# Decoder layer: causal attention, cross-attention and a 4-bit-quantized gated MLP

A Trainium2 kernel in Tile, and a series of changes to it. Each change is traced through the code, then its result is given.

The kernel keeps eight residual tiles `xr` in SBUF and walks 64 attention steps, one per pair of head group and batch row. In each step `att_s` forms masked scores and softmax, `att_t` transposes the probabilities, `att_v` applies them to V, and `att_o` projects and adds into `xr`; `proj_q`, `proj_k` and `proj_v` prepare the next unit of four steps in between. Each fp32 matmul operand is split into a high and a low F32R part, so TensorE multiplies in two or three passes; ScalarE and VectorE evacuate PSUM, and ScalarE and GpSimd split the weights. The last steps interleave cross-attention through pool `xa`, and the MLP then accumulates in PSUM with a rescaling by scale ratios between quantization groups. Tile derives all semaphores from the accesses, and the slot counts of the pools and PSUM banks decide how far work may run ahead.

## The inputs

The reference program's inputs, by name, type and shape:

~~~text
x: float32 [8, 128, 512]
ctx_4096: float32 [8, 128, 512]
L0_attn_w_q: float32 [512, 4096]
L0_attn_w_k: float32 [512, 1024]
L0_attn_w_v: float32 [512, 1024]
L0_attn_w_o: float32 [4096, 512]
L0_ffn_gate_qweight: int32 [64, 1376]
L0_ffn_gate_scales: float16 [4, 1376]
L0_ffn_gate_zeros: int32 [4, 172]
L0_ffn_up_qweight: int32 [64, 1376]
L0_ffn_up_scales: float16 [4, 1376]
L0_ffn_up_zeros: int32 [4, 172]
L0_ffn_down_qweight: int32 [172, 512]
L0_ffn_down_scales: float16 [11, 512]
L0_ffn_down_zeros: int32 [11, 64]
~~~

## The kernel

This version passes the check below.

~~~python
from contextlib import ExitStack
import concourse.bass as bass
import concourse.tile as tile
from concourse import mybir
from concourse.masks import make_identity
from concourse._compat import with_exitstack
F32 = mybir.dt.float32
F32R = mybir.dt.float32r
F16 = mybir.dt.float16
BF16 = mybir.dt.bfloat16
I32 = mybir.dt.int32
I8 = mybir.dt.int8
AF = mybir.ActivationFunctionType
ALU = mybir.AluOpType
PSUM = bass.MemoryType.PSUM
P = 128
B = 8
H = 512
KT = 4
NG = 8
GH = 4
NH = 32
HB = 4
TH = 512
INTER = 1376
NFT = 11
EPS = 1e-5
SCALE = 128 ** -0.5
BIG = 3.0e38
NEG = -1.0e37
TINY = 1.0e-20
NF_POOL = {"g": (0, 1, 2, 3, 4, 9, 10), "u": (0, 1, 2, 3, 4)}
@with_exitstack
def tile_decoder(
    ctx: ExitStack,
    tc: tile.TileContext,
    x: bass.AP,
    cx: bass.AP,
    wq: bass.AP,
    wk: bass.AP,
    wv: bass.AP,
    wo: bass.AP,
    gq: bass.AP,
    gs: bass.AP,
    gz: bass.AP,
    uq: bass.AP,
    us: bass.AP,
    uz: bass.AP,
    dq: bass.AP,
    dsc: bass.AP,
    dz: bass.AP,
    out: bass.AP,
):
    nc = tc.nc
    def pool(name, bufs=1, **kw):
        return tc.alloc_tile_pool(name=name, bufs=bufs, **kw)
    const = pool("const")
    xres = pool("xres")
    small = pool("small", 4)
    nqp = pool("nq")
    ident = const.tile([P, P], F32, name="ident")
    make_identity(nc, ident)
    mask = const.tile([P, P], F32, name="mask")
    nc.gpsimd.memset(mask, 0.0)
    nc.gpsimd.affine_select(
        mask, mask, [[-1, P]], ALU.is_ge, NEG, base=0, channel_multiplier=1
    )
    mhalf = const.tile([P, 1], F32, name="mhalf")
    nc.vector.memset(mhalf, -0.5)
    sh = const.tile([P, 1], I32, name="sh")
    nc.gpsimd.iota(sh, [[0, 1]], base=0, channel_multiplier=1)
    nc.vector.tensor_scalar(sh, sh, 7, 2, ALU.bitwise_and, ALU.logical_shift_left)
    xr = [xres.tile([P, H], F32, name=f"xr{b}", tag=f"xr{b}") for b in range(B)]
    def split(hi, lo, src, lo_eng=None):
        a = nc.scalar.copy(hi, src)
        b = (lo_eng or nc.vector).tensor_tensor(lo, src, hi.bitcast(F32), ALU.subtract)
        return a, b
    def issue_after(later, earlier):
        tc.add_manual_dep(
            later.ins,
            earlier.ins.name,
            mybir.DependencyInfo(mybir.DependencyClass.NoSync, mybir.DependencyReason.DATA),
            reason="pace",
        )
    def mm3(ps, parts, start=True, stop=True):
        n = len(parts)
        for i, (lh, ll, rh, rl) in enumerate(parts):
            nc.tensor.matmul(ps, lh, rh, start=start and i == 0, stop=False)
            nc.tensor.matmul(ps, lh, rl, start=False, stop=False)
            nc.tensor.matmul(ps, ll, rh, start=False, stop=stop and i == n - 1)
    def layernorm(dst, src):
        st = small.tile([P, 6], F32, name="st", tag="st")
        mv = small.tile([P, 2], F32, name="mv", tag="mv")
        first = nc.vector.bn_stats(st, src)
        nc.vector.bn_aggr(mv, st)
        rs = small.tile([P, 1], F32, name="rs", tag="rs")
        nc.vector.tensor_scalar(rs, mv[:, 1:2], EPS, None, ALU.add)
        rstd = small.tile([P, 1], F32, name="rstd", tag="rstd")
        power = nc.gpsimd.tensor_tensor(rstd, rs, mhalf, ALU.pow)
        last = nc.vector.tensor_scalar(
            dst, src, mv[:, 0:1], rstd, ALU.subtract, ALU.mult
        )
        return first, power, last
    psum = pool("psum", space=PSUM)
    BANKS = {"j": 2, "s": 2, "t": 1, "a": 1, "o": 2}
    def bank(tag, shape, name):
        return psum.tile(shape, F32, name=name, tag=tag, bufs=BANKS[tag])
    wop = pool("wo", 8)
    work = pool("work", 2)
    vp = pool("v", 8)
    kp = pool("k", 2)
    qp = pool("q", 6)
    rawp = pool("raw", 3)
    hp = pool("hT", side="right")
    wqp = pool("wq", 5, side="right")
    wkp = pool("wk", 1, side="right")
    wvp = pool("wv", 1, side="right")
    deqp = pool("deq", 1, side="right")
    hT = [
        [hp.tile([P, KT, TH], F32R, name=f"hT{p}{h}", tag=f"hT{p}{h}") for h in range(2)]
        for p in "hl"
    ]
    def prep(wpool, shape, src, name, fetched=None):
        raw = fetched or fetch(shape, src)
        hi = wpool.tile(shape, F32R, name=name + "h", tag=name + "h")
        lo = wpool.tile(shape, F32R, name=name + "l", tag=name + "l")
        return (hi, lo), split(hi, lo, raw, nc.gpsimd)
    def fetch(shape, src):
        raw = rawp.tile(shape, F32, name="raw", tag="raw")
        nc.sync.dma_start(raw, src)
        return raw
    wq_t, wk_t, wv_t, wo_t = {}, {}, {}, {}
    q_t, k_t, v_t = {}, {}, {}
    def cols(w, h):
        return w[:, h * P : (h + 1) * P].rearrange("(kt p) d -> p kt d", p=P)
    def prep_wq(h, fetched=None):
        wq_t[h], ins = prep(wqp, [P, KT, P], cols(wq, h), "wq", fetched)
        return ins
    def prep_wk(g, fetched=None):
        wk_t[g], ins = prep(wkp, [P, KT, P], cols(wk, g), "wk", fetched)
        return ins
    def prep_wv(pr, i):
        wv_t[pr, i], _ = prep(
            wvp,
            [P, 2, 2 * P],
            wv[i * 2 * P : (i + 1) * 2 * P, pr * 2 * P : (pr + 1) * 2 * P].rearrange(
                "(kt p) d -> p kt d", p=P
            ),
            f"wv{i}",
        )
    def prep_wo(h):
        wo_t[h], _ = prep(wop, [P, H], wo[h * P : (h + 1) * P, :], "wo")
    def transpose4(src, tag):
        ps = bank(tag, [P, KT, P], "ps_x")
        for k in range(KT):
            nc.tensor.transpose(ps[:, k, :], src[:, k * P : (k + 1) * P], ident)
        return ps
    def load_h(b, tag="s"):
        half, bb = divmod(b, HB)
        h1 = work.tile([P, H], F32, name="h1", tag=tag)
        ln = layernorm(h1, xr[b])
        ps = transpose4(h1, "o")
        cs = slice(bb * P, (bb + 1) * P)
        return ln + split(hT[0][half][:, :, cs], hT[1][half][:, :, cs], ps)
    def proj(ps, w, half, cs):
        wh, wl = w
        mm3(
            ps,
            [
                (wh[:, k, :], wl[:, k, :], hT[0][half][:, k, cs], hT[1][half][:, k, cs])
                for k in range(KT)
            ],
        )
    def proj_q(g, half, j, pieces=(slice(0, TH),)):
        ps = bank("j", [P, TH], "ps_q")
        qh = qp.tile([P, TH], F32R, name="qh", tag="qh")
        ql = qp.tile([P, TH], F32R, name="ql", tag="ql")
        q_t[g, half, j] = qh, ql
        for cs in pieces:
            proj(ps[:, cs], wq_t[g * GH + j], half, cs)
            split(qh[:, cs], ql[:, cs], ps[:, cs])
            yield
    def proj_k(g, half, pieces=((0, HB),)):
        ps = bank("j", [P, HB, P], "ps_k")
        k2 = kp.tile([P, HB, 2, P], F32R, name="k2", tag="k2")
        k_t[g, half] = k2
        for b0, b1 in pieces:
            cs = slice(b0 * P, b1 * P)
            proj(ps[:, b0:b1, :].rearrange("p b t -> p (b t)"), wk_t[g], half, cs)
            split(k2[:, b0:b1, 0, :], k2[:, b0:b1, 1, :], ps[:, b0:b1, :])
            yield
    def proj_v(pr, b):
        half, bb = divmod(b, HB)
        cs = slice(bb * P, (bb + 1) * P)
        ps = bank("j", [P, 2 * P], "ps_v")
        parts = []
        for k in range(KT):
            wh, wl = wv_t[pr, k // 2]
            parts.append(
                (
                    hT[0][half][:, k, cs],
                    hT[1][half][:, k, cs],
                    wh[:, k % 2, :],
                    wl[:, k % 2, :],
                )
            )
        mm3(ps, parts)
        vh = vp.tile([P, 2 * P], F32R, name="vh", tag="vh")
        vl = vp.tile([P, 2 * P], F32R, name="vl", tag="vl")
        split(vh, vl, ps)
        v_t[pr, b] = vh, vl
    def softmax_rows(s, psums, nheads, masked, mul_eng):
        negm = small.tile([P, nheads], F32, name="negm", tag="negm")
        sums = small.tile([P, nheads], F32, name="sums", tag="sums")
        rec = small.tile([P, nheads], F32, name="rec", tag="rec")
        j = 0
        for ps in psums:
            n = ps.shape[1]
            if masked:
                nc.vector.tensor_tensor(
                    s[:, j : j + n, :],
                    ps[:, :, P : 2 * P],
                    mask.unsqueeze(1).to_broadcast([P, n, P]),
                    ALU.add,
                )
            else:
                nc.scalar.copy(s[:, j : j + n, :], ps[:, :, P : 2 * P])
            for i in range(n):
                nc.vector.tensor_tensor_reduce(
                    s[:, j + i, :],
                    ps[:, i, 0:P],
                    s[:, j + i, :],
                    -SCALE,
                    BIG,
                    ALU.add,
                    ALU.min,
                    negm[:, j + i : j + i + 1],
                )
            j += n
        for i in range(nheads):
            nc.scalar.activation(
                s[:, i, :],
                s[:, i, :],
                AF.Exp,
                bias=negm[:, i : i + 1],
                scale=-1.0,
                accum_out=sums[:, i : i + 1],
            )
        nc.vector.reciprocal(rec, sums)
        mul_eng.tensor_tensor(
            s, s, rec.unsqueeze(2).to_broadcast([P, nheads, P]), ALU.mult
        )
    def run(gen):
        for _ in gen:
            pass
    st_p = {}
    st_t = {}
    st_a = {}
    def att_s(g, b):
        half, bb = divmod(b, HB)
        k2 = k_t[g, half]
        cs = slice(bb * P, (bb + 1) * P)
        pss = []
        for jp in range(2):
            ps = bank("s", [P, 2, 2 * P], "ps_sc")
            for i in range(2):
                qh, ql = q_t[g, half, 2 * jp + i]
                rhs = k2[:, bb, :, :].rearrange("p a t -> p (a t)")
                nc.tensor.matmul(ps[:, i, :], qh[:, cs], rhs, start=True, stop=False)
                nc.tensor.matmul(ps[:, i, :], ql[:, cs], rhs, start=False, stop=True)
            pss.append(ps)
        s = work.tile([P, GH, P], F32, name="s", tag="s")
        softmax_rows(s, pss, GH, True, nc.gpsimd)
        st_p[g, b] = s
    def att_t(g, b):
        pr = st_p.pop((g, b))
        ps = bank("t", [P, GH, P], "ps_pt")
        for j in range(GH):
            nc.tensor.transpose(ps[:, j, :], pr[:, j, :], ident)
        th = work.tile([P, GH * P], F32R, name="th", tag="th")
        tl = work.tile([P, GH * P], F32R, name="tl", tag="tl")
        split(th, tl, ps.rearrange("p a t -> p (a t)"))
        st_t[g, b] = th, tl
    def att_v(g, b):
        th, tl = st_t.pop((g, b))
        vh, vl = v_t[g // 2, b]
        cs = slice((g % 2) * P, (g % 2 + 1) * P)
        ps = bank("a", [P, GH * P], "ps_at")
        mm3(ps, [(vh[:, cs], vl[:, cs], th, tl)])
        ah = work.tile([P, GH * P], F32R, name="ah", tag="ah")
        al = work.tile([P, GH * P], F32R, name="al", tag="al")
        split(ah, al, ps)
        st_a[g, b] = ah, al
    def att_o(g, b):
        ah, al = st_a.pop((g, b))
        ps = bank("o", [P, H], "ps_o")
        parts = []
        for j in range(GH):
            wh, wl = wo_t[g * GH + j]
            js = slice(j * P, (j + 1) * P)
            parts.append((ah[:, js], al[:, js], wh, wl))
        mm3(ps, parts)
        return nc.vector.tensor_tensor(xr[b], ps, xr[b], ALU.add)
    n8 = {
        "g": nqp.tile([P, KT, INTER], I8, name="n8g"),
        "u": nqp.tile([P, KT, INTER], I8, name="n8u"),
        "d": nqp.tile([P, NFT, H], I8, name="n8d"),
    }
    quant = {
        "g": (gq, gz, gs, KT, INTER),
        "u": (uq, uz, us, KT, INTER),
        "d": (dq, dz, dsc, NFT, H),
    }
    sT = {}
    rT = {}
    def col_scales(m, after):
        _, _, src, ngr, n = quant[m]
        nt = (n + P - 1) // P
        sT[m] = nqp.tile([P, nt, ngr], F32, name="sT" + m)
        nc.gpsimd.memset(sT[m], 1.0)
        ps = bank("j", [P, nt, ngr], "ps_st")
        for c0 in range(0, n, H):
            cw = min(n - c0, H)
            s16 = deqp.tile([P, 2 * H], F16, name="s16", tag="qr", bufs=2)
            nc.sync.dma_start(s16[:ngr, :cw], src[:, c0 : c0 + cw])
            s32 = deqp.tile([P, H], F32, name="s32", tag="qr", bufs=2)
            issue_after(nc.vector.tensor_copy(s32[:ngr, :cw], s16[:ngr, :cw]), after)
            for k in range(0, cw, P):
                w = min(P, cw - k)
                nc.tensor.transpose(
                    ps[:w, (c0 + k) // P, :], s32[:ngr, k : k + w], ident[:ngr, :ngr]
                )
        full = n // P
        nc.scalar.copy(sT[m][:, :full, :], ps[:, :full, :])
        if full < nt:
            w = n - full * P
            nc.scalar.copy(sT[m][:w, full, :], ps[:w, full, :])
        rT[m] = nqp.tile([P, nt, ngr], F32, name="rT" + m)
        nc.vector.tensor_scalar(rT[m], sT[m], 0.0, TINY, ALU.is_equal, ALU.mult)
        nc.vector.tensor_tensor(sT[m], sT[m], rT[m], ALU.add)
        nc.vector.reciprocal(rT[m], sT[m])
        nc.vector.tensor_tensor(
            rT[m][:, :, : ngr - 1], sT[m][:, :, : ngr - 1], rT[m][:, :, 1:], ALU.mult
        )
    def dequant(m, g, c0, c1, after):
        qsrc, zsrc, _, _, _ = quant[m]
        n = c1 - c0
        rows = min(16, qsrc.shape[0] - g * 16)
        p = rows * 8
        qr = deqp.tile([P, H], I32, name="qr", tag="qr", bufs=2)
        nc.sync.dma_start(
            qr[:p, :n],
            qsrc[g * 16 : g * 16 + rows, c0:c1]
            .rearrange("r n -> r () n")
            .to_broadcast([rows, 8, n]),
        )
        zw = deqp.tile([P, H // 8], I32, name="zw", tag="zw", bufs=2)
        nc.sync.dma_start(
            zw[:p, : n // 8],
            zsrc[g : g + 1, c0 // 8 : c1 // 8].to_broadcast([p, n // 8]),
        )
        zi = deqp.tile([P, H // 8, 8], I32, name="zi", tag="zi", bufs=1)
        for e in range(8):
            ins = nc.vector.tensor_scalar(
                zi[:p, : n // 8, e],
                zw[:p, : n // 8],
                4 * e,
                15,
                ALU.logical_shift_right,
                ALU.bitwise_and,
            )
            issue_after(ins, after)
        qi = deqp.tile([P, H], I32, name="qi", tag="qi", bufs=1)
        nc.vector.tensor_scalar(
            qi[:p, :n], qr[:p, :n], sh[:p], 15, ALU.logical_shift_right, ALU.bitwise_and
        )
        nc.vector.scalar_tensor_tensor(
            n8[m][:p, g, c0:c1],
            qi[:p, :n],
            -1.0,
            zi[:p, : n // 8, :].rearrange("p a e -> p (a e)"),
            ALU.add,
            ALU.subtract,
        )
    chunks = []
    for m in "gud":
        _, _, _, ngr, n = quant[m]
        for g in range(ngr):
            for c0 in range(0, n, H):
                chunks.append((m, g, c0, min(n, c0 + H)))
    def load_x(b):
        nc.sync.dma_start(xr[b], x[b])
    load_x(0)
    load_x(1)
    raw_k = fetch([P, KT, P], cols(wk, 0))
    load_x(2)
    load_x(3)
    raw_q = fetch([P, KT, P], cols(wq, 0))
    kgen = proj_k(0, 0, ((0, 2), (2, 4)))
    qgen = proj_q(0, 0, 0, (slice(0, 2 * P), slice(2 * P, 4 * P)))
    ln0 = load_h(0, "s")
    ln1 = load_h(1, "th")
    prep_wk(0, raw_k)
    next(kgen)
    ln2 = load_h(2, "ah")
    ln3 = load_h(3, "tl")
    issue_after(ln2[0], ln1[2])
    issue_after(ln2[2], ln1[4])
    issue_after(ln3[2], ln1[4])
    hi, lo = prep_wq(0, raw_q)
    issue_after(hi, ln1[3])
    issue_after(lo, ln3[1])
    next(qgen)
    next(kgen)
    next(qgen)
    warm = const.tile([P, TH], BF16, name="warm")
    nc.vector.memset(warm, 0.0)
    ps = bank("a", [P, TH], "ps_w")
    for _ in range(12):
        nc.tensor.matmul(ps, warm[:, :P], warm, start=True, stop=True)
    for j in range(1, GH):
        prep_wq(j)
    prep_wv(0, 0)
    prep_wv(0, 1)
    for j in range(1, GH):
        run(proj_q(0, 0, j))
    for b in range(HB, B):
        load_x(b)
    for b in range(HB):
        proj_v(0, b)
    for b in range(HB, B):
        ln = load_h(b)
        issue_after(ln[0], ln3[4])
    for j in range(GH):
        prep_wo(j)
    fl = {}
    xt = {"x": "j", "s": "j", "o": "j"}
    def x0(b):
        c = xa.tile([P, H], F32, name="c", tag="c")
        nc.sync.dma_start(c, cx[b])
        ch = xa.tile([P, H], F32R, name="ch", tag="ch")
        cl = xa.tile([P, H], F32R, name="cl", tag="cl")
        split(ch, cl, c, nc.gpsimd)
        psc = transpose4(c, xt["x"])
        c2 = xa.tile([P, KT, 2, P], F32R, name="c2", tag="c2", bufs=1)
        split(c2[:, :, 0, :], c2[:, :, 1, :], psc)
        fl["c", b] = ch, cl, c2
    def xA(b):
        h2 = xa.tile([P, H], F32, name="h2", tag="h", bufs=1)
        layernorm(h2, xr[b])
        psq = transpose4(h2, xt["x"])
        qh = xa.tile([P, KT, P], F32R, name="xqh", tag="xqh")
        ql = xa.tile([P, KT, P], F32R, name="xql", tag="xql", bufs=1)
        split(qh, ql, psq)
        fl["q", b] = qh, ql
    def xB(b):
        ch, cl, c2 = fl["c", b]
        qh, ql = fl.pop(("q", b))
        pss = bank(xt["s"], [P, 1, 2 * P], "ps_xs")
        for k in range(KT):
            rhs = c2[:, k, :, :].rearrange("p a t -> p (a t)")
            nc.tensor.matmul(pss[:, 0, :], qh[:, k, :], rhs, start=k == 0, stop=False)
            nc.tensor.matmul(pss[:, 0, :], ql[:, k, :], rhs, start=False, stop=k == KT - 1)
        s = xa.tile([P, 1, P], F32, name="xs", tag="xs")
        softmax_rows(s, [pss], 1, False, nc.vector)
        ph = xa.tile([P, P], F32R, name="xph", tag="xph")
        pl_ = xa.tile([P, P], F32R, name="xpl", tag="xpl")
        split(ph, pl_, s[:, 0, :])
        fl["p", b] = ph, pl_
    def xC(b):
        ch, cl, c2 = fl.pop(("c", b))
        ph, pl_ = fl.pop(("p", b))
        pso = bank(xt["o"], [P, H], "ps_xo")
        mm3(pso, [(ph, pl_, ch, cl)])
        nc.vector.tensor_tensor(xr[b], pso, xr[b], ALU.add)
    units = [(g, h) for g in range(NG - 2) for h in range(2)]
    units += [(NG - 2, 0), (NG - 1, 0), (NG - 2, 1), (NG - 1, 1)]
    steps = [(g, h * HB + bb) for g, h in units for bb in range(HB)]
    XATT = len(steps) - 2 * HB
    def projects_v(u):
        return u < len(units) and units[u][0] % 2 == 0
    free = [
        i for i in range(8, XATT) if not (projects_v(i // HB + 1) and i % HB in (1, 2))
    ]
    chunk_steps = free[: len(chunks)]
    assert len(chunk_steps) == len(chunks)
    x_steps = {
        1: lambda: (x0(0), xA(0)),
        2: lambda: (xB(0), x0(1), xA(1)),
        3: lambda: (xC(0), xB(1), x0(2), xA(2)),
        4: lambda: (xC(1), xB(2), x0(3), xA(3)),
        5: lambda: (xC(2), xB(3), h3_load(0), h3_load(1)),
        6: lambda: (xC(3), h3_load(2), x0(4)),
        7: lambda: (h3_load(3), xA(4)),
    }
    nf = {}
    def nf_load(m, t):
        w = min(P, INTER - t * P)
        if t < 5:
            nf[m, t] = wqp.tile(
                [P, KT, P], F32R, name="nf", tag={"g": "wqh", "u": "wql"}[m]
            )
        else:
            nf[m, t] = wop.tile(
                [P, KT, P], F32R, name="nf", tag={"g": "woh", "u": "wol"}[m]
            )
        eng = nc.gpsimd.tensor_copy if t in NF_POOL[m] else nc.scalar.copy
        eng(nf[m, t][:, :, :w], n8[m][:, :, t * P : t * P + w])
    h3 = {}
    def h3_load(b, tag="j"):
        half, bb = divmod(b, HB)
        if bb == 0:
            h3[half] = [
                hp.tile([P, KT, TH], F32R, name=f"h3{p}", tag=f"hT{p}{half}") for p in "hl"
            ]
        t = xa.tile([P, H], F32, name="h3", tag="h", bufs=1)
        layernorm(t, xr[b])
        ps = transpose4(t, tag)
        cs = slice(bb * P, (bb + 1) * P)
        split(h3[half][0][:, :, cs], h3[half][1][:, :, cs], ps)
    att_s(0, 0)
    prev = None
    for i, (g, b) in enumerate(steps):
        u, bb = divmod(i, HB)
        half = b // HB
        if i == XATT + 1:
            for pl in (deqp, wvp, wkp):
                pl.release()
            xa = pool("xa", 2, side="right", reuse_waits="tile")
        att_t(g, b)
        def proj_piece():
            if u + 1 == len(units):
                return
            ng, nhalf = units[u + 1]
            if bb == 0:
                run(proj_k(ng, nhalf))
            run(proj_q(ng, nhalf, bb))
            if projects_v(u + 1) and bb in (1, 2):
                for q in range(2):
                    proj_v(ng // 2, nhalf * HB + (bb - 1) * 2 + q)
        last = bb == HB - 1
        if i + 1 < len(steps) and not last:
            att_s(*steps[i + 1])
        if prev is not None:
            paced = att_o(*prev)
        att_v(g, b)
        proj_piece()
        if i + 1 < len(steps) and last:
            att_s(*steps[i + 1])
        if u + 2 < len(units) and units[u + 2][0] != units[u + 1][0]:
            prep_wq(units[u + 2][0] * GH + bb)
            if bb == 1:
                prep_wk(units[u + 2][0])
        if u + 1 < len(units) and units[u + 1][0] != g:
            prep_wo(units[u + 1][0] * GH + bb)
        if g % 2 == 0 and half == 1 and bb >= 2 and g // 2 + 1 < NG // 2:
            prep_wv(g // 2 + 1, bb - 2)
        if 3 <= i < 6:
            col_scales("gud"[i - 3], paced)
        if i in chunk_steps:
            dequant(*chunks[chunk_steps.index(i)], paced)
        if i - XATT in x_steps:
            x_steps[i - XATT]()
        for t in range(9):
            if i == XATT + (t + 1 if t < 5 else t - 1):
                nf_load("g", t)
                nf_load("u", t)
        prev = (g, b)
    att_o(*prev)
    for pl in (rawp, qp, kp, vp, work):
        pl.release()
    fw = pool("fw", reuse_waits="tile")
    fp = pool("fp", 2, reuse_waits="tile")
    ring = ["j", "s", "o"]
    count = [0, 0]
    class Chain:
        def __init__(self, rounds, w, ratios, parts, finish, act=None):
            self.rounds, self.w, self.ratios = rounds, w, ratios
            self.parts, self.finish, self.act = parts, finish, act
        def emit(self, r):
            if r == 0:
                count[0] += 1
                self.ps = bank(ring[count[0] % 3], [P, TH], "ps_c")
            ps = self.ps[: self.w]
            lh, rh, rl = self.parts(r)
            nc.tensor.matmul(ps, lh, rh, start=r == 0, stop=False, skip_group_check=r > 0)
            nc.tensor.matmul(ps, lh, rl, start=False, stop=True, skip_group_check=r > 0)
            if r == self.rounds - 1:
                self.finish(ps)
                return
            sc = self.ratios[: self.w, r : r + 1]
            count[1] += 1
            act = count[1] % 2 if self.act is None or r < 8 else self.act
            if act:
                nc.scalar.activation(ps, ps, AF.Copy, scale=sc)
            else:
                nc.vector.tensor_scalar(ps, ps, sc, None, ALU.mult)
    sg_t = {}
    it_t = {}
    def gate_up(half, t, m):
        w = min(P, INTER - t * P)
        def parts(g):
            hh, hl = h3[half]
            return nf[m, t][:, g, :w], hh[:, g, :], hl[:, g, :]
        def finish(ps):
            sc = sT[m][:w, t, KT - 1 : KT]
            if m == "g":
                sg = fp.tile([P, TH], F32, name="sg", tag="sg")
                nc.scalar.activation(sg[:w], ps, AF.Silu, scale=sc)
                sg_t[half, t] = sg
                return
            sg = sg_t.pop((half, t))
            pr = fp.tile([P, TH], F32, name="pr", tag="pr")
            nc.vector.scalar_tensor_tensor(pr[:w], ps, sc, sg[:w], ALU.mult, ALU.mult)
            ih = fw.tile([P, TH], F32R, name="ih", tag="ih", bufs=NFT)
            il = fw.tile([P, TH], F32R, name="il", tag="il", bufs=NFT)
            split(ih[:w], il[:w], pr[:w], nc.gpsimd if t % 2 or half == 0 else nc.vector)
            it_t[half, t] = ih, il
        return Chain(KT, w, rT[m][:, t, :], parts, finish)
    nd_t = {}
    def down_w(g):
        w = min(P, INTER - g * P)
        nd_t[g] = fw.tile([P, H], F32R, name="nfd", tag="nfd", bufs=NFT)
        for c in range(0, H, H // 2):
            cs = slice(c, c + H // 2)
            nc.gpsimd.tensor_copy(nd_t[g][:w, cs], n8["d"][:w, g, cs])
    def down(half, ct):
        cs = slice(ct * P, (ct + 1) * P)
        def parts(g):
            w = min(P, INTER - g * P)
            ih, il = it_t[half, g]
            return nd_t[g][:w, cs], ih[:w], il[:w]
        def finish(ps):
            o = late[0].tile([P, TH], F32, name="oT", tag="oT", bufs=4)
            sc = sT["d"][:, ct, NFT - 1 : NFT]
            if ct % 2:
                nc.scalar.activation(o, ps, AF.Copy, scale=sc)
            else:
                nc.vector.tensor_scalar(o, ps, sc, None, ALU.mult)
            pt = bank("ta"[ct % 2], [P, HB, P], "ps_f")
            for bb in range(HB):
                nc.tensor.transpose(pt[:, bb, :], o[:, bb * P : (bb + 1) * P], ident)
            o16 = late[0].tile([P, HB, P], F16, name="o16", tag="o16", bufs=2)
            nc.scalar.copy(o16, pt)
            ob = late[0].tile([P, HB, P], F32, name="ob", tag="ob", bufs=2)
            for bb in range(HB):
                b = half * HB + bb
                nc.vector.tensor_tensor(
                    ob[:, bb, :], xr[b][:, cs], o16[:, bb, :], ALU.add
                )
            nc.sync.dma_start(
                out[half * HB : (half + 1) * HB, :, cs].rearrange("b p c -> p b c"), ob
            )
        return Chain(NFT, P, rT["d"][:, ct, :], parts, finish, ct % 2 if half else None)
    xt.update(x="t", s="a", o="a")
    late = []
    def free_xa():
        xa.release()
        late.append(pool("late", side="right", reuse_waits="tile"))
    NC = 2 * NFT
    events = []
    D0, G1 = NC, NC + NFT
    D1 = G1 + NC
    for half, (gs_, ds_) in enumerate([(0, D0), (G1, D1)]):
        for c in range(NC):
            ch = gate_up(half, c // 2, "gu"[c % 2])
            for r in range(KT):
                events.append((gs_ + c + r, 1, c, lambda ch=ch, r=r: ch.emit(r)))
        for ct in range(KT):
            ch = down(half, ct)
            for r in range(NFT):
                st = ct * (0.5 if half else 1)
                events.append((ds_ + st + r, 1, NC + ct, lambda ch=ch, r=r: ch.emit(r)))
    xs = [
        lambda: (xB(4), x0(5), xA(5)),
        lambda: (xC(4), xB(5)),
        lambda: (x0(6), xA(6), h3_load(4, "t")),
        lambda: (xC(5), xB(6)),
        lambda: (x0(7), xA(7), h3_load(5, "t")),
        lambda: (xC(6), xB(7)),
        lambda: (xC(7), h3_load(6, "t")),
        lambda: h3_load(7, "t"),
        free_xa,
    ]
    for k, f in enumerate(xs):
        events.append((3 * k, 0, 1, f))
    for g in range(NFT):
        events.append((8 + g, 2, 0, lambda g=g: down_w(g)))
    for t in range(9, NFT):
        for k, m in enumerate("gu"):
            events.append((6 + 2 * (t - 9) + k, 2, 0, lambda m=m, t=t: nf_load(m, t)))
    for e in sorted(events, key=lambda e: e[:3]):
        e[3]()
    for pl in (late[0], wqp, hp, fp, fw, wop, psum, nqp, small, xres, const):
        pl.release()
_INS = [
    "x",
    "ctx_4096",
    "L0_attn_w_q",
    "L0_attn_w_k",
    "L0_attn_w_v",
    "L0_attn_w_o",
    "L0_ffn_gate_qweight",
    "L0_ffn_gate_scales",
    "L0_ffn_gate_zeros",
    "L0_ffn_up_qweight",
    "L0_ffn_up_scales",
    "L0_ffn_up_zeros",
    "L0_ffn_down_qweight",
    "L0_ffn_down_scales",
    "L0_ffn_down_zeros",
]
_OUTS = [((8, 128, 512), "float32")]
def kernel(**inputs):
    import numpy as _np
    import concourse.bacc as _bacc
    import concourse.tile as _tile
    from concourse import mybir as _mybir
    from concourse.bass_utils import run_bass_kernel_spmd as _run
    nc = _bacc.Bacc(
        "TRN2", target_bir_lowering=False, num_devices=1, dynamic_dma_scratch_size=1024
    )
    arrays, args = {}, []
    for name in _INS:
        a = _np.ascontiguousarray(inputs[name])
        arrays[f"in_{name}_dram"] = a
        args.append(
            nc.dram_tensor(
                f"in_{name}_dram", a.shape, _mybir.dt.from_np(a.dtype), kind="ExternalInput"
            ).ap()
        )
    for i, (shape, dtype) in enumerate(_OUTS):
        dt = _mybir.dt.from_np(_np.dtype(dtype))
        args.append(nc.dram_tensor(f"out_{i}_dram", shape, dt, kind="ExternalOutput").ap())
    with _tile.TileContext(nc, schedule_with_timeline_sim=True) as tc:
        tile_decoder(tc, *args)
    r = _run(nc, [arrays], core_ids=[0])
    got = tuple(r.results[0][f"out_{i}_dram"] for i in range(len(_OUTS)))
    return got[0]
~~~

## The check

Each version is built for the chip and then run in the instruction-level simulator with its race detector on. The run must end, and the outputs must be finite and agree with the reference within bounds. A version can fail by a data race (a PSUM bank conflict among them), a semaphore race, a deadlock, NaN or inf, wrong values, a read of memory that it has not written, or a refusal by the build. The simulator fills memory that was never written with NaN and refuses most reads of bytes that still belong to an earlier tile. Tile gives a tile its slot at its first write; tiles of one tag take their slots in the order in which the code first writes them, while other ready work may be reordered; a deadlock over slots is found when the kernel is built.

## Change 1, to the kernel above

~~~diff
--- before.py
+++ after.py
@@ -29,6 +29,7 @@
 BIG = 3.0e38
 NEG = -1.0e37
 TINY = 1.0e-20
+PSCALE = 2.0**15
 NF_POOL = {"g": (0, 1, 2, 3, 4, 9, 10), "u": (0, 1, 2, 3, 4)}
 @with_exitstack
 def tile_decoder(
@@ -109,7 +110,7 @@
     work = pool("work", 2)
     vp = pool("v", 8)
     kp = pool("k", 2)
-    qp = pool("q", 6)
+    qp = pool("q", 7)
     rawp = pool("raw", 3)
     hp = pool("hT", side="right")
     wqp = pool("wq", 5, side="right")
@@ -271,15 +272,22 @@
             pss.append(ps)
         s = work.tile([P, GH, P], F32, name="s", tag="s")
         softmax_rows(s, pss, GH, True, nc.gpsimd)
-        st_p[g, b] = s
+        rows = s.rearrange("p a t -> p (a t)")
+        pb = work.tile([P, 2, GH * P], F16, name="pb", tag="pb", bufs=1)
+        nc.scalar.activation(pb[:, 0, :], rows, AF.Copy, scale=PSCALE)
+        nc.gpsimd.scalar_tensor_tensor(
+            pb[:, 1, :], rows, PSCALE, pb[:, 0, :], ALU.mult, ALU.subtract
+        )
+        pt = work.tile([P, 2 * GH, P], F16, name="pt", tag="pt")
+        nc.sync.dma_start_transpose(pt, pb.rearrange("p a t -> p (a t)"))
+        st_p[g, b] = pt
     def att_t(g, b):
-        pr = st_p.pop((g, b))
-        ps = bank("t", [P, GH, P], "ps_pt")
-        for j in range(GH):
-            nc.tensor.transpose(ps[:, j, :], pr[:, j, :], ident)
-        th = work.tile([P, GH * P], F32R, name="th", tag="th")
-        tl = work.tile([P, GH * P], F32R, name="tl", tag="tl")
-        split(th, tl, ps.rearrange("p a t -> p (a t)"))
+        pt = st_p.pop((g, b))
+        th = work.tile([P, GH * P], F32R, name="th", tag="th", bufs=1)
+        tl = work.tile([P, GH * P], F32R, name="tl", tag="tl", bufs=1)
+        for k, t in enumerate((th, tl)):
+            half = pt[:, k * GH : (k + 1) * GH, :].rearrange("p a t -> p (a t)")
+            nc.vector.tensor_scalar(t, half, 1.0 / PSCALE, None, ALU.mult)
         st_t[g, b] = th, tl
     def att_v(g, b):
         th, tl = st_t.pop((g, b))
@@ -287,8 +295,8 @@
         cs = slice((g % 2) * P, (g % 2 + 1) * P)
         ps = bank("a", [P, GH * P], "ps_at")
         mm3(ps, [(vh[:, cs], vl[:, cs], th, tl)])
-        ah = work.tile([P, GH * P], F32R, name="ah", tag="ah")
-        al = work.tile([P, GH * P], F32R, name="al", tag="al")
+        ah = work.tile([P, GH * P], F32R, name="ah", tag="ah", bufs=1)
+        al = work.tile([P, GH * P], F32R, name="al", tag="al", bufs=1)
         split(ah, al, ps)
         st_a[g, b] = ah, al
     def att_o(g, b):
@@ -413,7 +421,7 @@
     next(qgen)
     next(kgen)
     next(qgen)
-    warm = const.tile([P, TH], BF16, name="warm")
+    warm = work.tile([P, TH], BF16, name="warm", tag="pb", bufs=1)
     nc.vector.memset(warm, 0.0)
     ps = bank("a", [P, TH], "ps_w")
     for _ in range(12):
@@ -518,7 +526,18 @@
         ps = transpose4(t, tag)
         cs = slice(bb * P, (bb + 1) * P)
         split(h3[half][0][:, :, cs], h3[half][1][:, :, cs], ps)
+    def proj_piece(u, j):
+        if u >= len(units):
+            return
+        g, half = units[u]
+        if j == 0:
+            run(proj_k(g, half))
+        run(proj_q(g, half, j))
+        if projects_v(u) and j in (1, 2):
+            for q in range(2):
+                proj_v(g // 2, half * HB + (j - 1) * 2 + q)
     att_s(0, 0)
+    proj_piece(1, 0)
     prev = None
     for i, (g, b) in enumerate(steps):
         u, bb = divmod(i, HB)
@@ -527,26 +546,13 @@
             for pl in (deqp, wvp, wkp):
                 pl.release()
             xa = pool("xa", 2, side="right", reuse_waits="tile")
-        att_t(g, b)
-        def proj_piece():
-            if u + 1 == len(units):
-                return
-            ng, nhalf = units[u + 1]
-            if bb == 0:
-                run(proj_k(ng, nhalf))
-            run(proj_q(ng, nhalf, bb))
-            if projects_v(u + 1) and bb in (1, 2):
-                for q in range(2):
-                    proj_v(ng // 2, nhalf * HB + (bb - 1) * 2 + q)
-        last = bb == HB - 1
-        if i + 1 < len(steps) and not last:
+        if i + 1 < len(steps):
             att_s(*steps[i + 1])
+        proj_piece(*divmod(i + 1 + HB, HB))
         if prev is not None:
             paced = att_o(*prev)
+        att_t(g, b)
         att_v(g, b)
-        proj_piece()
-        if i + 1 < len(steps) and last:
-            att_s(*steps[i + 1])
         if u + 2 < len(units) and units[u + 2][0] != units[u + 1][0]:
             prep_wq(units[u + 2][0] * GH + bb)
             if bb == 1:
~~~

The change transposes the probabilities as scaled fp16 halves by DMA, sets `th`, `tl`, `ah` and `al` to one slot in the attention functions, and runs `proj_piece` one step earlier. Two things are to be checked: whether `load_h` requests the same slot counts for `th`, `tl` and `ah` as `att_t` and `att_v`, and whether `nc.gpsimd.scalar_tensor_tensor` is a legal instruction for filling `pb`.

`load_h` still calls `work.tile([P, H], F32, name="h1", tag=tag)` with no count, so `load_h(1, "th")`, `load_h(2, "ah")` and `load_h(3, "tl")` take the default 2 of `work = pool("work", 2)`. `att_t` now requests `th` and `tl` with `bufs=1`, and `att_v` requests `ah` with `bufs=1`. One tag needs one slot count, so 2 against 1 is a fault; it would be met at the first `att_t`, in trip `i = 0`.

`pb[:, 1, :]` is filled by `nc.gpsimd.scalar_tensor_tensor(`, which multiplies `rows` by `PSCALE` and subtracts `pb[:, 0, :]`. Everywhere else the kernel issues this instruction as `nc.vector.scalar_tensor_tensor`, in `dequant` and in `gate_up`. It exists for VectorE alone, and the build rejects it as soon as it is created on GpSimd.

The order in the code settles which fault is met. The `load_h` calls run first and agree among themselves. Then comes `att_s(0, 0)`, before `for i, (g, b) in enumerate(steps):`, and it creates the GpSimd instruction. The build stops there, before any `att_t` can request `th`.

Verdict: the build refuses it.

Result: the version was refused by the build.

~~~text
ValueError: I-566: Engine Pool is invalid for TensorScalarPtr instruction. Must be DVE. A scalar_tensor_tensor runs only on the Vector engine (DVE), and the compiler refuses the program. Use nc.vector.scalar_tensor_tensor
  line 742, in kernel: tile_decoder(tc, *args)
  line 539, in tile_decoder: att_s(0, 0)
  line 278, in att_s: nc.gpsimd.scalar_tensor_tensor(
~~~

## Change 2, to the kernel above

~~~diff
--- before.py
+++ after.py
@@ -29,6 +29,7 @@
 BIG = 3.0e38
 NEG = -1.0e37
 TINY = 1.0e-20
+PSCALE = 2.0**15
 NF_POOL = {"g": (0, 1, 2, 3, 4, 9, 10), "u": (0, 1, 2, 3, 4)}
 @with_exitstack
 def tile_decoder(
@@ -518,7 +519,18 @@
         ps = transpose4(t, tag)
         cs = slice(bb * P, (bb + 1) * P)
         split(h3[half][0][:, :, cs], h3[half][1][:, :, cs], ps)
+    def proj_piece(u, j):
+        if u >= len(units):
+            return
+        g, half = units[u]
+        if j == 0:
+            run(proj_k(g, half))
+        run(proj_q(g, half, j))
+        if projects_v(u) and j in (1, 2):
+            for q in range(2):
+                proj_v(g // 2, half * HB + (j - 1) * 2 + q)
     att_s(0, 0)
+    proj_piece(1, 0)
     prev = None
     for i, (g, b) in enumerate(steps):
         u, bb = divmod(i, HB)
@@ -527,26 +539,13 @@
             for pl in (deqp, wvp, wkp):
                 pl.release()
             xa = pool("xa", 2, side="right", reuse_waits="tile")
-        att_t(g, b)
-        def proj_piece():
-            if u + 1 == len(units):
-                return
-            ng, nhalf = units[u + 1]
-            if bb == 0:
-                run(proj_k(ng, nhalf))
-            run(proj_q(ng, nhalf, bb))
-            if projects_v(u + 1) and bb in (1, 2):
-                for q in range(2):
-                    proj_v(ng // 2, nhalf * HB + (bb - 1) * 2 + q)
-        last = bb == HB - 1
-        if i + 1 < len(steps) and not last:
+        if i + 1 < len(steps):
             att_s(*steps[i + 1])
+        proj_piece(*divmod(i + 1 + HB, HB))
         if prev is not None:
             paced = att_o(*prev)
+        att_t(g, b)
         att_v(g, b)
-        proj_piece()
-        if i + 1 < len(steps) and last:
-            att_s(*steps[i + 1])
         if u + 2 < len(units) and units[u + 2][0] != units[u + 1][0]:
             prep_wq(units[u + 2][0] * GH + bb)
             if bb == 1:
~~~

The change hoists `proj_piece` out of the loop, runs it one step earlier, places `att_t` after the next step's `att_s`, and defines `PSCALE`. Two things are to be checked: whether the six slots of `qh` and `ql` let every `proj_q` proceed given when `att_s` last reads the older tiles, and whether `k_t`, `wq_t` and `wk_t` hold the right unit's tiles at each use.

`proj_q` makes tile 4u + j for head j of unit u, and with `qp = pool("q", 6)` tile n takes the slot of tile n − 6. Piece (u+1, j) is issued at `i` = 4u + j − 1. The tiles of unit u are last read by `att_s` of step 4u + 3, issued at `i` = 4u + 2. Pieces j = 0, 1 and 3 find their readers already issued. Piece j = 2, at 4u + 1, needs tile 4u, read one trip later. That `att_s` needs earlier Q and K tiles, the `s` banks, and the `s` slot freed by `att_t` of step 4u + 1. None of these needs tile 4u + 6 or the `j` bank its `ps_q` holds, so `att_s` is scheduled ahead and no circle forms.

`proj_k` of unit u+1, at 4u − 1, takes the slot of unit u−1, last read at 4u − 2. `prep_wk` at 4u + 1 lies between the `proj_k` calls at 4u − 1 and 4u + 3. `prep_wq` writes head `bb` at 4u + bb, read at 4u + bb + 3. With five slots, its slot's last reader is issued by 4u + bb − 2. `PSCALE` is unused.

Verdict: it passes the check.

Result: the version passed the check.

## Change 3, to the kernel above

~~~diff
--- before.py
+++ after.py
@@ -413,7 +413,7 @@
     next(qgen)
     next(kgen)
     next(qgen)
-    warm = const.tile([P, TH], BF16, name="warm")
+    warm = work.tile([P, TH], BF16, name="warm", tag="pb", bufs=1)
     nc.vector.memset(warm, 0.0)
     ps = bank("a", [P, TH], "ps_w")
     for _ in range(12):
~~~

The change moves the `warm` tile from the `const` pool to the `work` pool under a tag `pb` with one slot. Two things are to be checked: whether the `work` pool with the slot for `pb` fits in SBUF beside the other live pools, and whether the `memset` of `warm` and the twelve matmuls that read it are complete before those bytes are reused.

`warm` is [128, 512] in BF16, 1 KiB per partition. In `const` its bytes stay reserved for the whole kernel; in `work`, tag `pb` with one slot, they stay reserved until `work` is released. While both pools are live, `const` falls from 2.0625 to 1.0625 KiB and `work` rises from 20 to 21, so the left-side pools still sum to 142.3125 KiB. With `hT` (32), `wq` (20) and `xa` (27) the peak stays at 221.3125 KiB. After `work` is released, `fw` and `fp` find 1 KiB more than in the kernel. The pools fit.

`nc.vector.memset(warm, 0.0)` writes the tile and the twelve matmuls read it; Tile orders them by that access. No other printed tile uses tag `pb`, so the slot is never handed on inside `work`. The matmuls write `ps_w` in tag `a`, which has one bank, so the first `ps_at` of `att_v` must wait for all twelve. The bytes are next used by `fw`, opened with `reuse_waits="tile"` after `work` is released, and its writers wait for the accesses of the tiles that lay there. The reuse is ordered.

Verdict: it passes the check.

Result: the version passed the check.

## Change 4, on top of change 2

~~~diff
--- before.py
+++ after.py
@@ -110,7 +110,7 @@
     work = pool("work", 2)
     vp = pool("v", 8)
     kp = pool("k", 2)
-    qp = pool("q", 6)
+    qp = pool("q", 7)
     rawp = pool("raw", 3)
     hp = pool("hT", side="right")
     wqp = pool("wq", 5, side="right")
@@ -158,7 +158,7 @@
         return ps
     def load_h(b, tag="s"):
         half, bb = divmod(b, HB)
-        h1 = work.tile([P, H], F32, name="h1", tag=tag)
+        h1 = work.tile([P, H], F32, name="h1", tag=tag, bufs=2 if tag in ("s", "pt") else 1)
         ln = layernorm(h1, xr[b])
         ps = transpose4(h1, "o")
         cs = slice(bb * P, (bb + 1) * P)
@@ -210,7 +210,7 @@
         vl = vp.tile([P, 2 * P], F32R, name="vl", tag="vl")
         split(vh, vl, ps)
         v_t[pr, b] = vh, vl
-    def softmax_rows(s, psums, nheads, masked, mul_eng):
+    def softmax_rows(s, psums, nheads, masked, mul_eng, scale=None):
         negm = small.tile([P, nheads], F32, name="negm", tag="negm")
         sums = small.tile([P, nheads], F32, name="sums", tag="sums")
         rec = small.tile([P, nheads], F32, name="rec", tag="rec")
@@ -248,6 +248,8 @@
                 accum_out=sums[:, i : i + 1],
             )
         nc.vector.reciprocal(rec, sums)
+        if scale is not None:
+            mul_eng.tensor_scalar(rec, rec, scale, None, ALU.mult)
         mul_eng.tensor_tensor(
             s, s, rec.unsqueeze(2).to_broadcast([P, nheads, P]), ALU.mult
         )
@@ -288,8 +290,8 @@
         cs = slice((g % 2) * P, (g % 2 + 1) * P)
         ps = bank("a", [P, GH * P], "ps_at")
         mm3(ps, [(vh[:, cs], vl[:, cs], th, tl)])
-        ah = work.tile([P, GH * P], F32R, name="ah", tag="ah")
-        al = work.tile([P, GH * P], F32R, name="al", tag="al")
+        ah = work.tile([P, GH * P], F32R, name="ah", tag="ah", bufs=1)
+        al = work.tile([P, GH * P], F32R, name="al", tag="al", bufs=1)
         split(ah, al, ps)
         st_a[g, b] = ah, al
     def att_o(g, b):
@@ -414,7 +416,7 @@
     next(qgen)
     next(kgen)
     next(qgen)
-    warm = const.tile([P, TH], BF16, name="warm")
+    warm = work.tile([P, TH], BF16, name="warm", tag="pb", bufs=1)
     nc.vector.memset(warm, 0.0)
     ps = bank("a", [P, TH], "ps_w")
     for _ in range(12):
~~~

The change sets `qp` to seven slots, `ah` and `al` to one, gives `load_h` a tag-dependent slot count, moves `warm` to `work`, and adds a `scale` branch to `softmax_rows`. Two things are to be checked: whether `load_h` and `att_t` request equal slot counts for `th` and `tl`, and whether `att_o` finishes with `ah` and `al` before the next `att_v` writes them.

`load_h(1, "th")` and `load_h(3, "tl")` run in the prologue and request their tiles with `bufs=2 if tag in ("s", "pt") else 1`, that is 1. `att_t`, which the diff does not touch, requests `th = work.tile([P, GH * P], F32R, name="th", tag="th")` and takes the default of `work = pool("work", 2)`, that is 2. All tiles of one tag share one set of slots and must name one count. For `s` the counts are 2 and 2, for `ah` 1 and 1; for `th` and `tl` they are 1 and 2.

`att_v` writes `ah` and `al`, and the next trip reads them in `paced = att_o(*prev)`, which stands ahead of that trip's `att_t(g, b)` and `att_v(g, b)`. The reader is issued before the next writer of the single slot, so this place holds.

In trip `i = 0` the code runs `att_s(*steps[1])` and `proj_piece(1, 1)`, and then `att_t(0, 0)`. Its first request gives tag `th` two slots where the prologue gave one, and the build refuses it. The equal fault of `tl` is one line further on and is not met.

Verdict: the build refuses it.

Result: the version was refused by the build.

~~~text
AssertionError: In a pool, same tags must have the same bufs, align_bytes and offset, but bufs 2 != 1 or align_bytes 32 != 32 or offset None != None for th
  line 737, in kernel: tile_decoder(tc, *args)
  line 549, in tile_decoder: att_t(g, b)
  line 283, in att_t: th = work.tile([P, GH * P], F32R, name="th", tag="th")
~~~

## Change 5, on top of change 2

~~~diff
--- before.py
+++ after.py
@@ -110,7 +110,7 @@
     work = pool("work", 2)
     vp = pool("v", 8)
     kp = pool("k", 2)
-    qp = pool("q", 6)
+    qp = pool("q", 7)
     rawp = pool("raw", 3)
     hp = pool("hT", side="right")
     wqp = pool("wq", 5, side="right")
@@ -158,7 +158,7 @@
         return ps
     def load_h(b, tag="s"):
         half, bb = divmod(b, HB)
-        h1 = work.tile([P, H], F32, name="h1", tag=tag)
+        h1 = work.tile([P, H], F32, name="h1", tag=tag, bufs=2 if tag in ("s", "pt") else 1)
         ln = layernorm(h1, xr[b])
         ps = transpose4(h1, "o")
         cs = slice(bb * P, (bb + 1) * P)
@@ -210,7 +210,7 @@
         vl = vp.tile([P, 2 * P], F32R, name="vl", tag="vl")
         split(vh, vl, ps)
         v_t[pr, b] = vh, vl
-    def softmax_rows(s, psums, nheads, masked, mul_eng):
+    def softmax_rows(s, psums, nheads, masked, mul_eng, scale=None):
         negm = small.tile([P, nheads], F32, name="negm", tag="negm")
         sums = small.tile([P, nheads], F32, name="sums", tag="sums")
         rec = small.tile([P, nheads], F32, name="rec", tag="rec")
@@ -248,6 +248,8 @@
                 accum_out=sums[:, i : i + 1],
             )
         nc.vector.reciprocal(rec, sums)
+        if scale is not None:
+            mul_eng.tensor_scalar(rec, rec, scale, None, ALU.mult)
         mul_eng.tensor_tensor(
             s, s, rec.unsqueeze(2).to_broadcast([P, nheads, P]), ALU.mult
         )
@@ -271,16 +273,21 @@
                 nc.tensor.matmul(ps[:, i, :], ql[:, cs], rhs, start=False, stop=True)
             pss.append(ps)
         s = work.tile([P, GH, P], F32, name="s", tag="s")
-        softmax_rows(s, pss, GH, True, nc.gpsimd)
-        st_p[g, b] = s
+        softmax_rows(s, pss, GH, True, nc.gpsimd, PSCALE)
+        rows = s.rearrange("p a t -> p (a t)")
+        pb = work.tile([P, 2, GH * P], F16, name="pb", tag="pb", bufs=1)
+        nc.scalar.copy(pb[:, 0, :], rows)
+        nc.gpsimd.tensor_tensor(pb[:, 1, :], rows, pb[:, 0, :], ALU.subtract)
+        pt = work.tile([P, 2 * GH, P], F16, name="pt", tag="pt")
+        nc.sync.dma_start_transpose(pt, pb.rearrange("p a t -> p (a t)"))
+        st_p[g, b] = pt
     def att_t(g, b):
-        pr = st_p.pop((g, b))
-        ps = bank("t", [P, GH, P], "ps_pt")
-        for j in range(GH):
-            nc.tensor.transpose(ps[:, j, :], pr[:, j, :], ident)
-        th = work.tile([P, GH * P], F32R, name="th", tag="th")
-        tl = work.tile([P, GH * P], F32R, name="tl", tag="tl")
-        split(th, tl, ps.rearrange("p a t -> p (a t)"))
+        pt = st_p.pop((g, b))
+        th = work.tile([P, GH * P], F32R, name="th", tag="th", bufs=1)
+        tl = work.tile([P, GH * P], F32R, name="tl", tag="tl", bufs=1)
+        for k, t in enumerate((th, tl)):
+            half = pt[:, k * GH : (k + 1) * GH, :].rearrange("p a t -> p (a t)")
+            nc.vector.tensor_scalar(t, half, 1.0 / PSCALE, None, ALU.mult)
         st_t[g, b] = th, tl
     def att_v(g, b):
         th, tl = st_t.pop((g, b))
@@ -288,8 +295,8 @@
         cs = slice((g % 2) * P, (g % 2 + 1) * P)
         ps = bank("a", [P, GH * P], "ps_at")
         mm3(ps, [(vh[:, cs], vl[:, cs], th, tl)])
-        ah = work.tile([P, GH * P], F32R, name="ah", tag="ah")
-        al = work.tile([P, GH * P], F32R, name="al", tag="al")
+        ah = work.tile([P, GH * P], F32R, name="ah", tag="ah", bufs=1)
+        al = work.tile([P, GH * P], F32R, name="al", tag="al", bufs=1)
         split(ah, al, ps)
         st_a[g, b] = ah, al
     def att_o(g, b):
~~~

The change scales `rec` by `PSCALE` on GpSimd, transposes the probabilities as fp16 halves by DMA, gives `qp` seven slots, and sets `pb`, `th`, `tl`, `ah` and `al` to one. Two things are to be checked: whether every tag shared with `load_h` has one slot count at all its call sites, and whether `pt` holds each head's transposed halves where `att_t` reads them.

`load_h` requests 2 slots for `s` and 1 for `th`, `ah` and `tl`. `att_s` takes the default 2 for `s`, and `att_t` and `att_v` name 1 for the others, so every shared tag has one count.

`pb` flattens to 1024 columns, eight blocks of 128: high halves of four heads, then low halves. By the shape of `pt`, the transpose puts block c at `pt[:, c, :]`, and `att_t` reads 0:4 and 4:8. The layout holds.

What decides is SBUF space when `xa` opens at `i == XATT + 1`. Per partition in KiB, the left side holds `const` 2.0625 with `warm`, `xres` 16, `small` 0.875, `nq` 17.375, `wo` 32, `work` 18, `v` 16, `k` 8, `q` 28 (7 slots, two 2 KiB tags) and `raw` 6: 144.3125. The right side holds `hT` 32 and `wq` 20. The Trainium skill (SBUF — State Buffer) gives 224 KiB less the DMA scratch; with `dynamic_dma_scratch_size=1024` at most 223 remain. That leaves at most 26.6875 KiB, while the tags of `xa` add up to 27. The pool cannot be placed, and the build refuses the kernel.

Verdict: the build refuses it.

Result: the version was refused by the build.

~~~text
ValueError: Not enough space for pool "xa" with 27 kb per partition, max_allocated=0 in MemoryType.SB. There was 26.53125 kb per partition left
  Pool allocated at kernel.py:57
  line 742, in kernel: tile_decoder(tc, *args)
  line 701, in tile_decoder: pl.release()
~~~

## Change 6, to the kernel above

~~~diff
--- before.py
+++ after.py
@@ -29,6 +29,7 @@
 BIG = 3.0e38
 NEG = -1.0e37
 TINY = 1.0e-20
+PSCALE = 2.0**15
 NF_POOL = {"g": (0, 1, 2, 3, 4, 9, 10), "u": (0, 1, 2, 3, 4)}
 @with_exitstack
 def tile_decoder(
@@ -109,7 +110,7 @@
     work = pool("work", 2)
     vp = pool("v", 8)
     kp = pool("k", 2)
-    qp = pool("q", 6)
+    qp = pool("q", 7)
     rawp = pool("raw", 3)
     hp = pool("hT", side="right")
     wqp = pool("wq", 5, side="right")
@@ -157,7 +158,7 @@
         return ps
     def load_h(b, tag="s"):
         half, bb = divmod(b, HB)
-        h1 = work.tile([P, H], F32, name="h1", tag=tag)
+        h1 = work.tile([P, H], F32, name="h1", tag=tag, bufs=2 if tag in ("s", "pt") else 1)
         ln = layernorm(h1, xr[b])
         ps = transpose4(h1, "o")
         cs = slice(bb * P, (bb + 1) * P)
@@ -271,15 +272,22 @@
             pss.append(ps)
         s = work.tile([P, GH, P], F32, name="s", tag="s")
         softmax_rows(s, pss, GH, True, nc.gpsimd)
-        st_p[g, b] = s
+        rows = s.rearrange("p a t -> p (a t)")
+        pb = work.tile([P, 2, GH * P], F16, name="pb", tag="pb", bufs=1)
+        nc.scalar.activation(pb[:, 0, :], rows, AF.Copy, scale=PSCALE)
+        nc.gpsimd.scalar_tensor_tensor(
+            pb[:, 1, :], rows, PSCALE, pb[:, 0, :], ALU.mult, ALU.subtract
+        )
+        pt = work.tile([P, 2 * GH, P], F16, name="pt", tag="pt")
+        nc.sync.dma_start_transpose(pt, pb.rearrange("p a t -> p (a t)"))
+        st_p[g, b] = pt
     def att_t(g, b):
-        pr = st_p.pop((g, b))
-        ps = bank("t", [P, GH, P], "ps_pt")
-        for j in range(GH):
-            nc.tensor.transpose(ps[:, j, :], pr[:, j, :], ident)
-        th = work.tile([P, GH * P], F32R, name="th", tag="th")
-        tl = work.tile([P, GH * P], F32R, name="tl", tag="tl")
-        split(th, tl, ps.rearrange("p a t -> p (a t)"))
+        pt = st_p.pop((g, b))
+        th = work.tile([P, GH * P], F32R, name="th", tag="th", bufs=1)
+        tl = work.tile([P, GH * P], F32R, name="tl", tag="tl", bufs=1)
+        for k, t in enumerate((th, tl)):
+            half = pt[:, k * GH : (k + 1) * GH, :].rearrange("p a t -> p (a t)")
+            nc.vector.tensor_scalar(t, half, 1.0 / PSCALE, None, ALU.mult)
         st_t[g, b] = th, tl
     def att_v(g, b):
         th, tl = st_t.pop((g, b))
@@ -518,7 +526,18 @@
         ps = transpose4(t, tag)
         cs = slice(bb * P, (bb + 1) * P)
         split(h3[half][0][:, :, cs], h3[half][1][:, :, cs], ps)
+    def proj_piece(u, j):
+        if u >= len(units):
+            return
+        g, half = units[u]
+        if j == 0:
+            run(proj_k(g, half))
+        run(proj_q(g, half, j))
+        if projects_v(u) and j in (1, 2):
+            for q in range(2):
+                proj_v(g // 2, half * HB + (j - 1) * 2 + q)
     att_s(0, 0)
+    proj_piece(1, 0)
     prev = None
     for i, (g, b) in enumerate(steps):
         u, bb = divmod(i, HB)
~~~

The change transposes the probabilities as scaled fp16 halves by DMA, resizes `qp`, `th`, `tl` and `load_h`'s tags, and adds an outer `proj_piece` called once before the loop. Two things are to be checked: whether `load_h` and `att_v` request equal slot counts for `ah`, and whether `nc.gpsimd.scalar_tensor_tensor` is a legal instruction for filling `pb`.

`load_h(2, "ah")` runs in the prologue with `bufs=2 if tag in ("s", "pt") else 1`, that is 1. `att_v` is unchanged and requests `ah = work.tile([P, GH * P], F32R, name="ah", tag="ah")` with the default 2 of `work = pool("work", 2)`. For `th` and `tl` both sides say 1, but for `ah` the counts are 1 and 2. One tag needs one slot count, so this is a fault, and it would be met at the first `att_v`, in trip `i = 0`.

In `att_s`, `pb[:, 0, :]` is written by an ACTIVATE with `scale=PSCALE`, and `pb[:, 1, :]` by `nc.gpsimd.scalar_tensor_tensor(`. The kernel's other uses of that instruction, in `dequant` and `gate_up`, go to `nc.vector`. It is an instruction of VectorE only, and the build refuses it when it is created on GpSimd.

`att_s(0, 0)` stands before both `proj_piece(1, 0)` and the loop. The prologue's `load_h` calls have given each tag a single count so far, so nothing stops the build earlier. It ends inside this first `att_s`, and neither the added projection nor the second request for `ah` is reached.

Verdict: the build refuses it.

Result: the version was refused by the build.

~~~text
ValueError: I-566: Engine Pool is invalid for TensorScalarPtr instruction. Must be DVE. A scalar_tensor_tensor runs only on the Vector engine (DVE), and the compiler refuses the program. Use nc.vector.scalar_tensor_tensor
  line 755, in kernel: tile_decoder(tc, *args)
  line 539, in tile_decoder: att_s(0, 0)
  line 278, in att_s: nc.gpsimd.scalar_tensor_tensor(
~~~
